# Macaron block: routed expert layer, top-k attention, second routed expert layer

A Trainium2 kernel in raw Bass, and a series of changes to it. Each change is traced through the code, then its result is given.

The kernel takes 32 tiles of 128 tokens, in 8 steps of 4 tiles, through a routed expert layer, attention and a second routed expert layer. It is written as one instruction stream per engine, ordered by semaphores, several of which `CREDITS` starts above zero. Pool scatters each step's normalised rows, two copies per token, to `xs` with 8 indirect stores out of a ring of `zz` buffers. Expert blocks of 128 rows are then loaded by SP, multiplied on TensorE with ScalarE and VectorE between, and stored by Pool from 12 slots of `yb` to `yt` at the row numbers in `idx`. `Weave` places the parts of these blocks among each engine's other work, and Pool puts iotas into `still` between indirect stores as pauses.

## The inputs

The reference program's inputs, by name, type and shape:

~~~text
L0_attn_x: float32 [8, 512, 128]
L0_attn_Wq: float32 [128, 128]
L0_attn_bq: float32 [128]
L0_attn_Wk: float32 [128, 128]
L0_attn_bk: float32 [128]
L0_attn_Wv: float32 [128, 128]
L0_attn_bv: float32 [128]
L0_attn_gamma: float32 [128]
L0_attn_beta: float32 [128]
L0_ffn_ln_gamma: float32 [128]
L0_ffn_ln_beta: float32 [128]
L0_ffn_router_w: float32 [8, 128]
L0_ffn_gate_up_w: float32 [8, 768, 128]
L0_ffn_down_w: float32 [8, 128, 384]
L0_ffn_shared_gate_up_w: float32 [256, 128]
L0_ffn_shared_down_w: float32 [128, 128]
~~~

## The kernel

This version passes the check below. Parts that the changes do not touch are left out, as marked.

~~~python
import itertools
from collections import namedtuple
from contextlib import ExitStack
import concourse.bass as bass
from concourse import mybir
F32 = mybir.dt.float32
BF16 = mybir.dt.bfloat16
I32 = mybir.dt.int32
ALU = mybir.AluOpType
ACT = mybir.ActivationFunctionType
AX_X = mybir.AxisListType.X
P = 128
D = 128
NT = 32
TB = 4
STEPS = 8
GROUPS = ((3, 3, 2), (7, 1))
LISTS = ((2, 3, 6, 8), (3, 5, 6, 7, 8))
NG = sum(len(g) for g in GROUPS)
FIRST_CHAINS = (0, 1, 2, 3, 5, 8)
LATE = (3,)
EMPTY_AT = ()
RING, XRING = STEPS, 4
NE = 8
FF = 384
FC = FF // P
XW = D + 1
RESULTS = 2 * NT * P
YB = 12
PAUSE, PAUSE_BEHIND_COPY = 460, 230
EPS = 1e-5
SCALE = 128 ** -0.5
SLOPE = 0.01
TAKEN = -3.0e38
TAKEN_BELOW = -2.9e38
RSQRT_SEED = float(0x5F3759DF)
KTOP = 32
NSTEP = 3
def sums(counts):
    return tuple(itertools.accumulate(counts, initial=0))
SPARE = NE - 1
Phase = namedtuple("Phase", "layer group steps at lo hi blocks first last")
def phases():
    group = 0
    for layer in range(2):
        for lo, end in itertools.pairwise(sums(GROUPS[layer])):
            listed, at = 0, lo
            for to in (n for n in LISTS[layer] if lo < n <= end):
                last = to == end
                upto = 2 * TB * (to - lo) + (SPARE if last else -SPARE)
                yield Phase(layer, group, end - lo, at, lo, to, upto - listed, at == lo, last)
                listed, at = upto, to
            group += 1
PHASE = tuple(phases())
PHASES = len(PHASE)
FLUSHES = sums(p.last for p in PHASE)
FIRST = sums(p.blocks for p in PHASE)
STEPS_OF = tuple(p.steps for p in PHASE if p.last)
REGION = tuple(TB * n * P + P for n in STEPS_OF)
ROWS = tuple(NE * r + SPARE * P for r in REGION)
ROW0 = sums(ROWS)
GROUP_ROWS = -(-ROW0[-1] // NG)
MOST_B = max(p.blocks for p in PHASE)
Turn = namedtuple("Turn", "a A J p mixed searched routed")
def turns():
    searched = [[None] * EMPTY_AT.count(s) + [s] for s in range(STEPS)]
    a = [None, None, *itertools.chain(*searched), None, None]
    of = [(a[n], a[n - 1], a[n - 2], None if n + 1 == len(a) or a[n + 1] in LATE else a[n + 1]) for n in range(2, len(a))]
    for n, t in enumerate(of):
        yield Turn(*t, *(sum(u[k] is not None for u in of[:n + 1]) for k in (1, 0, 2)))
TURNS = tuple(turns())
ALONE = (0,) + LATE
LAST_G = STEPS_OF[-1]
RUNS = (0, FIRST[len(LISTS[0])], FIRST[-1])
WEAVE = {
    "sp": """
        8 3 2 14 2 2 8 5 35 z1 8 50 z1 7 26 z2 58 5 10 2 4 60 4 2 z1 6 z1 2 z1 3 z6""",
    "pe": """
        z4 1 2 1 1 z1 1 2 z4 1 3 3 z1 2 4 2 9 z1 1 4 2 4 z1 1 4 3 4 z1 2 4 2 4 z1 2 106 3 z1 3 z1 17 3 z1 3 3 3 4 12 3 z1 3 6 1 7 12 4 3 8 z1 21 3 z1 3 z1 3 4
        7 z2 1 z1 3 4 z1 4 z1 3 4 11 1 z1 1 z1 1 1 z5 3 1 3 z1 1 3 4 z1 3 z1 3 4 12 1 z1 1 z1 3 4 z1 4 z1 3 2 8 z2 2 z2 2 19 4 3 6 z1 23 4 3 2 z2""",
    "act": """
        z11 1 2 1 z4 2 2 z6 1 z4 1 5 3 3 z4 6 3 z4 1 4 3 z4 1 6 3 1 11 4 66 z3 3 2 z1 3 9 z3 3 3 z5 1 2 3 9 z3 3 3 z5 3 z4 1 5 10 z3 3 3 2 z4 1 z3 17 z3 3 3
        z1 2 z1 2 5 z8 3 z1 1 z1 2 z8 6 z1 3 8 z8 2 1 1 z1 1 z8 1 z2 1 z7 2 z1 2 z1 1 2 z8 5 z1 3 9 z8 3 z1 1 z1 2 z8 6 z1 3 7 z14 2 1 10 z3 4 3 3 z4 15 2 1
        z1 3 3 3 7 5 6""",
    "dve": """
        z51 1 z3 1 z1 1 z6 1 z14 1 z7 1 z2 1 z1 1 z68 2 z9 1 z7 1 z13 1 z9 1 z4 1 z1 1 z10 1 z14 1 z13 2 z4 1 z1 1 z10 1 z10 1 z4 1 z1 1 z5 1 z2 18 z3 1 z5 1
        z4 1 z7 1 z11 1 1 z1 1 z3 1 z2 1 z3 1 z9 1 z8 1 z11 1 z4 1 z4 1 z3 1 z3 1 z3 1 z7 1 z13 1 1 1 z4 1 z4 1 z7 1 z6 1 z3 1 z9 1 z17 1 z12 1 z3 1 1 z5 1
        z12 1 z3 1 z3 1 z1 1 z6 1 z5 1 z8 1 z13 1 z28 1 z3 1 z4 1 z5 1 z7 1 z7 1 1 z89 2 z9 1 z32 1 z3 1 z4 1 z4 1 z8 1 z3 1 z4 1 z13 1 z40 1 1 1 z5 1 z6 1
        z46 1 z17 1 z2 1 z4 1 z10 1 z2 1 1 z23 1 z1 1 z19 1 1 z2 1 z14 4 z25 1 z16 2 z5 2 z2 30 z7 2 z7 2 z7 3 z7 2 z7 1 z7 1 z8""",
    "pool": """
        z20 1 1 z2 1 z1 1 z2 2 2 z2 4 z1 2 z1 2 z1 3 2 z1 1 z1 2 z1 2 1 1 2 z1 2 2 2 2 z1 4 4 4 4 4 3 5 z1 2 4 4 4 2 2 z1 28 18 6 z1 4 z1 4 z1 2 2 z1 6 8 z1 2
        2 z2 2 1 z2 1 z8 6 4 z1 2 2 2 z2 2 2 z1 6 z1 2 2 1 z5 1 z2 1 5 z1 2 4 2 z1 8 z1 2 2 4 2 z1 1 5 z3 2 6 3 5 z1 4 4""",
}
VALUES, AFTER, AFTER_LATE, PICKS, SHARED, SHARED_LATE = 9, 13, 12, 19, 26, 31
def block_parts(ahead=True):
    for e in range(NE):
        yield e, 4
    for lo, hi in itertools.pairwise(RUNS):
        down = lo
        if ahead:
# ... lines 101 to 116 left out
class Weave:
    def __init__(self, name, kinds, make, ahead=True):
        counts = [[0] * int(w[1:]) if w[0] == "z" else [int(w)] for w in WEAVE[name].split()]
        self.counts = itertools.chain(*counts)
        self.parts = (p for p in block_parts(ahead) if p[1] in kinds)
        self.make = make
    def __call__(self):
        for _ in range(next(self.counts)):
            self.make(*next(self.parts))
    def rest(self):
        assert next(self.counts, None) is None
        for p in self.parts:
            self.make(*p)
def macaron(nc, x, wq, bq, wk, bk, wv, bv, ga, ba, gf, bf, rw, guw, dnw, sguw, sdnw, out, xs, yt):
    ctx = ExitStack()
    with ctx:
        def sb(name, shape, dt=F32):
            return ctx.enter_context(nc.sbuf_tensor(name, shape, dt))
        def sem(name):
            return ctx.enter_context(nc.semaphore(name))
        def bank(name):
            return ctx.enter_context(nc.psum_tensor(name, [P, TB, P], F32))
# ... lines 139 to 145 left out
        def ff(t):
            return t[:, 0:FC, :].rearrange("p c f -> p (c f)")
# ... lines 148 to 154 left out
        blk_row = sb("blk_row", [P, MOST_B])
        result_no = sb("result_no", [P, NT, 2], I32)
        pads = sb("pads", [P, NE + SPARE, XW])
        ga_b, ba_b, bv_b = (sb(n, [P, D]) for n in ("ga_b", "ba_b", "bv_b"))
# ... lines 159 to 175 left out
        mv = sb("mv", [P, NT, 2])
        var_e = sb("var_e", [P, NT])
        rstd = sb("rstd", [P, NT])
        nw_t = sb("nw_t", [P, NT])
        nmr = sb("nmr", [P, NT])
        zz = [sb(f"zz{n}", [P, TB, 2, XW]) for n in range(RING)]
        nz_t = sb("nz_t", [P, TB, P])
        sel = sb("sel", [P, 2 * TB + 1, NE], BF16)
        pos = sb("pos", [P, TB, NE])
        r8 = sb("r8", [P, TB, NE])
        r8b = sb("r8b", [P, TB, NE])
        r16 = sb("r16", [P, 2, TB, NE])
        f4 = sb("f4", [P, TB])
        s_idx = [sb(f"s_idx{n}", [P, 2, TB], I32) for n in range(RING)]
        sg = sb("sg", [P, TB * P])
        sh = sb("sh", [P, TB, P])
        yg = [sb(f"yg{n}", [P, TB, 2, D]) for n in range(2)]
        raw_gu_row = raw_gu[:].rearrange("p e c d -> p (e c d)")
        ends_of_yg = sums([TB * 2 * D] * LAST_G)
        yg_last = [raw_gu_row[:, lo:lo + TB * 2 * D].rearrange("p (t c d) -> p t c d", c=2, d=D) for lo in ends_of_yg[:-1]]
        blocks_at = sums([ends_of_yg[-1], 4 * FF, YB * D])[1:]
        h_t = raw_gu_row[:, blocks_at[0]:blocks_at[1]].rearrange("p (k f) -> p k f", k=4)
        yb = raw_gu_row[:, blocks_at[1]:blocks_at[2]].rearrange("p (k d) -> p k d", k=YB)
        xn = [sb(f"xn{n}", [P, TB, D]) for n in range(XRING)]
        xn_t = sb("xn_t", [P, TB, P])
        q_t = sb("q_t", [P, TB, P])
        k_t = sb("k_t", [P, TB, P])
        v = sb("v", [P, TB, D])
        sc = sb("sc", [P, TB, P])
        top = sb("top", [P, TB, KTOP])
        wk_s = sb("wk_s", [P, TB, P])
        nmax = sb("nmax", [P, TB])
        ex = sb("ex", [P, TB, P])
        pr = sb("pr", [P, TB, P])
        psum_p = sb("psum_p", [P, TB])
        rinv = sb("rinv", [P, TB])
        pr_t = sb("pr_t", [P, TB, P])
        o = sb("o", [P, TB, D])
        rr = sb("rr", [P, TB, D])
        rn = sb("rn", [P, TB, D])
        gt = sb("gt", [P, NT, NE])
        g4 = sb("g4", [P, 6, NT])
        cnt = sb("cnt", [P, NE], I32)
        full = sb("full", [P, NE], I32)
        nbk = sb("nbk", [P, NE])
        more = sb("more", [P, NE])
        skip = sb("skip", [P, NE])
        skip_of = sb("skip_of", [P, NE])
        lead = sb("lead", [P, 1])
        listed = sb("listed", [P, NE + 1])
        bend = sb("bend", [P, NE])
        upto = sb("upto", [P, NE + 1])
        cmpb = sb("cmpb", [P, MOST_B, NE])
        cmpb2 = sb("cmpb2", [P, MOST_B, NE])
        be = sb("be", [P, MOST_B])
        bs = sb("bs", [P, MOST_B])
        tab_w = sb("tab_w", [P, FIRST[-1]], I32)
        tab_r = sb("tab_r", [P, FIRST[-1]], I32)
        ends = sb("ends", [P, NG * NE], I32)
        xin = sb("xin", [P, 4, XW])
        idx = sb("idx", [P, YB], I32)
        ws = raw_dn[:].rearrange("p (k e) f -> p k (e f)", k=4)
        x_t = sb("x_t", [P, 2, P])
        sil = sb("sil", [P, 3, FF])
        still = sb("still", [P, 2, PAUSE], I32)
        ld_f, ld_c, ld_sm, ld_qkv, ld_dn = (sem(n) for n in ("ld_f", "ld_c", "ld_sm", "ld_qkv", "ld_dn"))
        ld_gu = [sem(f"ld_gu{n}") for n in range(2)]
        ld_x = [sem(f"ld_x{n}") for n in range(len(FIRST_CHAINS) - 1)]
        cst, pc, pad_z = sem("cst"), sem("pc"), sem("pad_z")
        wt_ps, wt_a, wt_v, wq_ps, wq_v = (sem(n) for n in ("wt_ps", "wt_a", "wt_v", "wq_ps", "wq_v"))
        bn1, ag1, bn2, ag2, bn3, ag3, nw, nw2, nd = (sem(n) for n in ("bn1", "ag1", "bn2", "ag2", "bn3", "ag3", "nw", "nw2", "nd"))
        z_done, ids = sem("z_done"), sem("ids")
        nzT_ps, nzT_sb, lg_ps, lg_sb = (sem(n) for n in ("nzT_ps", "nzT_sb", "lg_ps", "lg_sb"))
        shG, shU, sg_done, shh, shD, xr_done = (sem(n) for n in ("shG", "shU", "sg_done", "shh", "shD", "xr_done"))
        rc, sel_done, pf_ps = (sem(n) for n in ("rc", "sel_done", "pf_ps"))
        scat = [sem(f"scat{n}") for n in range(RING)]
        tl, tl_e, bl, ended, tab, gts, run0, padded = (
            sem(n) for n in ("tl", "tl_e", "bl", "ended", "tab", "gts", "run0", "padded"))
        cb = sem("cb")
        yld = [sem(f"yld{n}") for n in range(2)]
        yld_last = [[sem(f"yld_last{n}_{h}") for h in range(2)] for n in range(LAST_G)]
        xn_done, xnT_ps, xnT_sb, q_ps, q_sb, k_ps, k_sb, v_ps, v_sb = (
            sem(n) for n in ("xn_done", "xnT_ps", "xnT_sb", "q_ps", "q_sb", "k_ps", "k_sb", "v_ps", "v_sb"))
        s_ps, sc_sb, tk, nm_done, ex_done, pr_done, ri_done, prT_ps, prT_sb, o_ps = (
            sem(n) for n in ("s_ps", "sc_sb", "tk", "nm_done", "ex_done", "pr_done", "ri_done", "prT_ps", "prT_sb", "o_ps"))
        o_sb = sem("o_sb")
        lr_done, rr_done, rn_done, rg_done, x2_done = (sem(n) for n in ("lr_done", "rr_done", "rn_done", "rg_done", "x2_done"))
        out_st, spare, rested = sem("out_st"), sem("spare"), sem("rested")
        passed = {e: sem(f"passed_{n}") for e, n in (
            (nc.vector.engine, "dve"), (nc.gpsimd.engine, "pool"), (nc.sync.engine, "sp"))}
        xin_ld = [sem(f"xin_ld{k}") for k in range(4)]
        ws_ld = [sem(f"ws_ld{k}") for k in range(4)]
        yst = [sem(f"yst{k}") for k in range(YB)]
        xT_ps, xT_sb, g_ps, u_ps, sil_done, h_done, y_ps, y_sb, idx_cp = (
            sem(n) for n in ("xT_ps", "xT_sb", "g_ps", "u_ps", "sil_done", "h_done", "y_ps", "y_sb", "idx_cp"))
        CREDITS = [(xT_ps, 4), (idx_cp, 4), (xT_sb, 3), (g_ps, 5), (u_ps, 4), (sil_done, 4), (h_done, 5),
                   (y_ps, 8), (y_sb, 6), (shh, 1), (xr_done, 1), (prT_sb, 1), (pr_done, TB), (ex_done, TB),
                   (nm_done, 1), (o_ps, 1), (o_sb, 1), (v_sb, 1), (x2_done, 1), (rn_done, TB), (cb, 2 * 2 * TB)]
        ctx.enter_context(nc.allow_low_precision(reason="rows' numbers are whole and below 2**24, exact in float32"))
        block = ctx.enter_context(nc.Block())
        N_NW = 3 + 3 * NSTEP
        FIRST_NORMS = len(FIRST_CHAINS) - 1
        ROUTE_AT, AFTER_AT = TB, 2 * TB
        N_PICK = 11
        N_ROWS = 4
        N_RC = N_PICK + N_ROWS
        N_TOP = 2 * TB * (KTOP // 8)
        N_SCAT = 2 * TB * 16
        N_CB = 2 * TB
        def apart(eng):
            eng.sem_inc(passed[eng.engine], 1)
        chain_alone, chain_at, rows_before = {}, {}, {}
        c, n_x, n_z = FIRST_NORMS, 0, STEPS
        def alone(p):
            nonlocal c, n_x
            rows_before[c], chain_alone[p] = (n_x, n_z), c
            c, n_x = c + 1, n_x + 1
        for s, f in enumerate(TURNS):
            if f.a in ALONE:
                alone(f.a)
            if f.p is not None or f.J is not None:
                rows_before[c], chain_at[s] = (n_x, n_z), c
                c, n_x, n_z = c + 1, n_x + (f.p is not None), n_z + (f.J is not None)
        ps_us = (ps_u, ps_h)
        def stored_by(B, k):
            return 16 * len(range(k, B, YB))
        def last_results(eng, n, h):
            tile, k = (PHASE[-1].lo + n) * TB, h * (TB // 2)
            rows = yt[2 * P * (tile + k):2 * P * (tile + k + TB // 2)].rearrange("(t p c) d -> p t c d", p=P, c=2)
            eng.dma_start(yg_last[n][:, k:k + TB // 2], rows).then_inc(yld_last[n][h], 16)
        def last_output(eng, n, h):
            tile = (PHASE[-1].lo + n) * TB + h * (TB // 2)
            eng.wait_ge(cb, (STEPS + PHASE[-1].lo + n) * N_CB + 2 * N_CB + (h + 1) * TB)
            eng.dma_start(out[tile:tile + TB // 2].rearrange("t p d -> p t d"), xres[:, tile:tile + TB // 2, :]).then_inc(out_st, 16)
        @block.sync
        def _(sp):
            for s, n in CREDITS:
                sp.sem_inc(s, n)
            def tokens(lo, hi, s):
                sp.dma_start(xres[:, lo:hi, :], x[lo:hi].rearrange("t p d -> p t d")).then_inc(s, 16)
            chains = list(itertools.pairwise(FIRST_CHAINS))
            for n, (lo, hi) in enumerate(chains[:3]):
                tokens(lo * TB, hi * TB, ld_x[n])
            sp.wait_ge(ld_sm, 16 * 3)
            half = NE // 2
            sp.dma_start(raw_gu[:, 0:half], guw[0:half].rearrange("e (c p) d -> p e c d", p=P)).then_inc(ld_gu[0], 16)
            sp.dma_start(raw_dn[:], dnw.rearrange("e p f -> p e f")).then_inc(ld_dn, 16)
            for n, (lo, hi) in enumerate(chains[3:], 3):
                tokens(lo * TB, hi * TB, ld_x[n])
                if n == 3:
                    sp.dma_start(raw_gu[:, half:], guw[half:].rearrange("e (c p) d -> p e c d", p=P)).then_inc(ld_gu[1], 16)
            def fill_spare(g):
                at = ROW0[g] + NE * REGION[g]
                sp.dma_start(xs[at:at + SPARE * P].rearrange("(s p) d -> p s d", p=P), pads[:, NE:, :]).then_inc(spare, 16)
                turn()
            rows, offs = {}, {}
            def several(table, at, n, most):
                _, r = nc.values_load_multi_w_load_instructions(table[0:1, bass.ds(at, n)], [mybir.EngineType.SP], min_val=0, max_val=most,
                                                                skip_runtime_bounds_check_because="the tables are made on the chip from counts within these bounds")
                return r
            def bisect(B):
                return sum(B >= f for f in FIRST) - 1
            def begin(ph):
                sp.wait_ge(tab, ph + 1)
                apart(sp)
                if PHASE[ph].last:
                    sp.wait_ge(padded, FLUSHES[ph + 1] * (16 * NE))
                    apart(sp)
                    sp.wait_ge(spare, 16 * (PHASE[ph].group + 1))
                    apart(sp)
                for J in range(PHASE[ph].at, PHASE[ph].hi):
                    R = PHASE[ph].layer * STEPS + J
                    sp.wait_ge(scat[R % RING], (R // RING + 1) * N_SCAT)
                    apart(sp)
            def read(B, table, regs, most):
                many = min(4, FIRST[bisect(B) + 1] - B)
                regs.update(enumerate(several(table, B, many, most), B))
            def slot(B, part):
                k = B % 4
                ph = bisect(B)
                if part == 0:
                    if B == 0:
                        sp.wait_ge(wt_a, 1 + 2 * NE)
                        sp.wait_ge(wt_v, 1 + NE)
                    if B == FIRST[ph]:
                        begin(ph)
                        read(B, tab_r, rows, ROW0[-1] - P)
                    sp.wait_ge(idx_cp, B + 1)
                    sp.dma_start(xin[:, k, :], xs[bass.ds(rows.pop(B), P), :]).then_inc(xin_ld[k], 16)
                else:
                    if B == FIRST[ph]:
                        read(B, tab_w, offs, (NE - 1) * FF)
                    sp.wait_ge(u_ps, B + 1)
                    sp.dma_start(ws[:, k, :], gu_t[:].rearrange("p e f -> p (e f)")[:, bass.ds(offs.pop(B) * 2, 2 * FF)]).then_inc(ws_ld[k], 16)
                    if (B - FIRST[ph]) % 4 == 2 and B + 2 < FIRST[ph + 1]:
                        read(B + 2, tab_r, rows, ROW0[-1] - P)
                        read(B + 2, tab_w, offs, (NE - 1) * FF)
            turn = Weave("sp", (0, 1), slot, ahead=False)
            def fill_all(g):
                sp.wait_ge(ended, g + 1)
# ... lines 376 to 381 left out
            def stored(ph):
                for B in range(FIRST[ph + 1], FIRST[ph + 1] + YB):
                    sp.wait_ge(yst[B % YB], stored_by(FIRST[ph + 1], B % YB))
                    apart(sp)
            def results_of(tile):
                return yt[2 * P * tile:2 * P * (tile + TB)].rearrange("(t p c) d -> p t c d", p=P, c=2)
# ... lines 388 to 392 left out
            def output(C, tile):
                sp.wait_ge(cb, C * N_CB + 3 * N_CB)
                sp.dma_start(out[tile:tile + TB].rearrange("t p d -> p t d"), xres[:, tile:tile + TB, :]).then_inc(out_st, 16)
                turn()
            sp.wait_ge(pad_z, 1)
# ... lines 398 to 414 left out
            F = PHASE[-1].lo
# ... lines 416 to 420 left out
            for n in range(LAST_G):
                last_output(sp, n, 0)
            sp.wait_ge(out_st, 16 * (STEPS + LAST_G))
            for k in range(YB):
                sp.wait_ge(yst[k], stored_by(FIRST[-1], k))
        @block.tensor
        def _(pe):
# ... lines 428 to 441 left out
            def prefixes_read(done):
                if done:
                    pe.wait_ge(rc, (done - 1) * N_RC + (N_PICK + 2))
# ... lines 445 to 452 left out
            def mix(A):
                pe.wait_ge(prT_sb, A + 2)
                pe.wait_ge(v_sb, A + 2)
                for k in range(TB):
                    t = pe.matmul(w1[:, k, :], pr_t[:, k, :], v[:, k, :], start=True, stop=True)
                t.then_inc(o_ps, 1)
            def turn_x(n, scored, done):
# ... lines 460 to 475 left out
            def queries(p):
                pe.wait_ge(wq_v, 1)
                pe.wait_ge(xnT_sb, p + 1)
                pe.matmul(w0[:], wq_t, xn_t[:], start=True, stop=True).then_inc(q_ps, 1)
            def keys(p, R, done):
                pe.wait_ge(v_sb, p + 1)
# ... lines 482 to 484 left out
                else:
                    prefixes_read(done)
                pe.matmul(w1[:], wk_t, xn_t[:], start=True, stop=True).then_inc(k_ps, 1)
            def logits(R):
                pe.wait_ge(nzT_sb, R + 1)
                for k in range(TB):
                    t = pe.matmul(ps_lg[:, k, :], nz_t[:, k, :], rw_t[:], start=True, stop=True)
                t.then_inc(lg_ps, 1)
            def values(a, done):
# ... lines 494 to 496 left out
                for k in range(TB):
                    t = pe.matmul(w1[:, k, :], xn_t[:, k, :], wv_t, start=True, stop=True)
                t.then_inc(v_ps, 1)
            def scores(a, done):
# ... lines 501 to 503 left out
                for k in range(TB):
                    t = pe.matmul(w0[:, k, :], q_t[:, k, :], k_t[:, k, :], start=True, stop=True)
                t.then_inc(s_ps, 1)
            def shared_up(R, a, p):
# ... lines 508 to 515 left out
                if a is None and p is None:
                    prefixes_read(R)
                pe.matmul(w0[:], sg_t, nz_t[:], start=True, stop=True).then_inc(shG, 1)
                pe.matmul(w1[:], su_t, nz_t[:], start=True, stop=True).then_inc(shU, 1)
            def prefixes(R, listed):
                pe.wait_ge(sel_done, R + 1)
                pe.wait_ge(shh, R + 2)
                pe.wait_ge(lg_sb, listed)
                pe.matmul(ps_pf, upper[:], sel[:, TB:, :], start=True, stop=False)
                for n in range(1, TB + 1):
                    t = pe.matmul(ps_pf, ones[:], sel[:, TB - n:2 * TB + 1 - n, :], start=False, stop=(n == TB))
                t.then_inc(pf_ps, 1)
            def shared_down(R):
                pe.wait_ge(shh, R + 2)
                for k in range(TB):
                    t = pe.matmul(w0[:, k, :], sh[:, k, :], sd_t, start=True, stop=True)
                t.then_inc(shD, 1)
            def expert(e):
# ... lines 534 to 548 left out
            def weights(B):
                return pe.value_load(tab_w[0:1, bass.ds(B, 1)], min_val=0, max_val=(NE - 1) * FF)
            def slot(B, part):
                k4, k = B % 4, B % 2
                if part == 4:
                    expert(B)
                elif part == 0:
                    if B == 0:
                        pe.wait_ge(wt_a, 1 + 2 * NE)
                        pe.wait_ge(wt_v, 1 + NE)
                    pe.wait_ge(xT_sb, B + 3)
                    pe.wait_ge(xin_ld[k4], (B - k4) * 4 + 16)
                    pe.transpose(ps_x[:, 0, :], xin[:, k4, 0:D], ident[:]).then_inc(xT_ps, 1)
                elif part == 1:
                    pe.wait_ge(xT_sb, B + 4)
                    pe.wait_ge(sil_done, B + 3)
                    pe.wait_ge(ws_ld[k4], (B - k4) * 4 + 16)
                    for c in range(FC):
                        t = pe.matmul(ps_g[k][:, c, :], ws[:, k4, c * P:(c + 1) * P], x_t[:, k, :], start=True, stop=True)
                    t.then_inc(g_ps, 1)
                elif part == 2:
                    pe.wait_ge(h_done, B + 4)
                    for c in range(FC):
                        t = pe.matmul(ps_us[k][:, c, :], ws[:, k4, FF + c * P:FF + (c + 1) * P], x_t[:, k, :], start=True, stop=True)
                    t.then_inc(u_ps, 1)
                    held[B] = weights(B)
                else:
                    off = held.pop(B)
                    pe.wait_ge(h_done, B + 6)
                    pe.wait_ge(y_sb, B + 6)
                    dn = dn_t[:].rearrange("p e f -> p (e f)")
                    for c in range(FC):
                        t = pe.matmul(ps_y[:, 0, :], h_t[:, k4, c * P:(c + 1) * P], dn[:, bass.ds(off + c * D, D)],
                                      start=(c == 0), stop=(c == FC - 1))
                    t.then_inc(y_ps, 1)
# ... lines 584 to 600 left out
            for f in TURNS:
# ... lines 602 to 604 left out
                R = None if J is None else STEPS + J
# ... lines 606 to 649 left out
        def _(act):
# ... lines 651 to 686 left out
            def first_rows(R):
                norm_z(R, R * TB, R * TB, max(n for n in range(FIRST_NORMS) if FIRST_CHAINS[n] <= R))
            def turn_p(A):
                act.wait_ge(prT_ps, A + 1)
                act.copy(pr_t[:], w1[:]).then_inc(prT_sb, 1)
# ... lines 692 to 699 left out
            def turn_x(a):
                act.wait_ge(xnT_ps, a + 1)
                act.copy(xn_t[:], w0[:]).then_inc(xnT_sb, 1)
            def turn_z(R):
                act.wait_ge(nzT_ps, R + 1)
                act.activation(nz_t[:], w1[:], ACT.Identity, bias=bf_c[:], scale=gf_c[:]).then_inc(nzT_sb, 1)
            def queries(a):
                act.wait_ge(q_ps, a + 1)
                act.activation(q_t[:], w0[:], ACT.Identity, bias=bq_c[:]).then_inc(q_sb, 1)
            def keys(a):
                act.wait_ge(k_ps, a + 1)
                act.activation(k_t[:], w1[:], ACT.Identity, bias=bk_c[:]).then_inc(k_sb, 1)
            def logits(R, tile):
                act.wait_ge(lg_ps, R + 1)
                act.copy(lg_all[:, bass.ds(tile, TB), :], ps_lg).then_inc(lg_sb, 1)
# ... lines 715 to 726 left out
            def shared(R):
                act.wait_ge(shG, R + 1)
                act.wait_ge(shh, R + 1)
                act.activation(sg[:], w0[:].rearrange("p t d -> p (t d)"), ACT.Silu).then_inc(sg_done, 1)
# ... lines 731 to 736 left out
            def gates_of_layer(n):
                for k, count in ((0, 1), (1, 7)):
                    act.wait_ge(tl, n * 9 + count)
                    t, s = ((gt[:], gt[:]), (g4[:, 4, :], g4[:, 3, :]))[k]
                    act.activation(t, s, ACT.Exp).then_inc(tl_e, 1)
                    turn()
            def slot(B, part):
                k4, k = B % 4, B % 2
                if part == 4:
                    expert(B)
                elif part == 0:
                    act.wait_ge(xT_ps, B + 5)
                    act.wait_ge(u_ps, B + 3)
                    act.activation(x_t[:, k, :], ps_x[:, 0, :], ACT.Identity, bias=bf_c[:], scale=gf_c[:]).then_inc(xT_sb, 1)
                elif part == 1:
                    act.wait_ge(g_ps, B + 6)
                    act.wait_ge(h_done, B + 3)
                    act.activation(sil[:, B % 3, :], ff(ps_g[k]), ACT.Silu).then_inc(sil_done, 1)
                else:
                    act.wait_ge(y_ps, B + 9)
                    ky = B % YB
                    if B >= YB:
                        act.wait_ge(yst[ky], stored_by(B, ky))
                    act.copy(yb[:, ky, :], ps_y[:, 0, :]).then_inc(y_sb, 1)
# ... lines 761 to 834 left out
        def _(dve):
            dve.memset(pads[:, :, 0:D], 0.0).then_inc(pad_z, 1)
            def expert(e):
                use = 3 * e + 1
                dve.wait_ge(wt_ps, 2 + use)
                dve.tensor_copy(gu_t[:, e, FF:2 * FF], ff(weight_banks[use % len(weight_banks)])).then_inc(wt_v, 1)
            def row(t):
                return t.rearrange("p t d -> p (t d)")
            def res(tile, k):
                return row(xres[:, bass.ds(tile + k, 1), :])
# ... lines 845 to 859 left out
            def stats_before(a, tile):
                dve.wait_ge(cb, a * N_CB + 3 * N_CB)
                apart(dve)
                stats(lambda k: res(tile, k), 0, bn1, ag1, a * TB, turn)
            def stats_after(A):
                dve.wait_ge(rr_done, A + 1)
                apart(dve)
                stats(lambda k: rr[:, k, :], AFTER_AT, bn2, ag2, A * TB, turn)
            def stats_route(R, A, tile):
                dve.wait_ge(x2_done, A + 2)
                apart(dve)
                stats(lambda k: res(tile, k), ROUTE_AT, bn3, ag3, R * TB, turn)
            N_NORM = 2 + 3 * NSTEP
            def newton(n, chain, at, lo, mid, hi):
# ... lines 874 to 885 left out
                if n == 1:
                    u = dve.tensor_scalar(y.bitcast(I32), w.bitcast(I32), -0.5, RSQRT_SEED, ALU.mult, ALU.add)
                elif n % 3 == 2:
                    u = dve.scalar_tensor_tensor(t, y, -0.5, y, ALU.mult, ALU.mult)
# ... lines 890 to 896 left out
            def centre(lo, hi, done):
                dve.scalar_tensor_tensor(nmr[:, lo:hi], mv[:, lo:hi, 0], -1.0, rstd[:, lo:hi], ALU.mult, ALU.mult).then_inc(done, 1)
# ... lines 899 to 905 left out
            def first_stats(R):
                if R in FIRST_CHAINS:
                    dve.wait_ge(ld_x[FIRST_CHAINS.index(R)], 16)
                stats(lambda k: res(R * TB, k), R * TB, bn3, ag3, R * TB, turn)
# ... lines 910 to 916 left out
            def bc(t):
                return t.rearrange("p (t o) -> p t o", o=1).broadcast_to([P, TB, NE])
            def tokens(t):
                return t.rearrange("p (o e) -> p o e", o=1).broadcast_to([P, TB, NE])
# ... lines 921 to 981 left out
                def link(ins):
                    chained(ins)
                    turn()
# ... lines 985 to 999 left out
            def region(g):
                return row(region0[:, bass.ds(g, 1), :])
            def region_ends(g):
                dve.tensor_copy(ends[:, bass.ds(g * NE, NE)], run[:]).then_inc(ended, 1)
            links_of_lists = [0]
            def block_list(ph):
# ... lines 1006 to 1008 left out
                def link(ins):
                    chained(ins)
                    turn()
                bn = blk_no[:, 0:nb].rearrange("p (b o) -> p b o", o=1).broadcast_to([P, nb, NE])
                def every(t):
                    return t.rearrange("p (o e) -> p o e", o=1).broadcast_to([P, nb, NE])
# ... lines 1015 to 1031 left out
                link(dve.tensor_reduce(be[:, 0:nb], cmpb[:, 0:nb, :], AX_X, ALU.add))
                dve.tensor_scalar(tab_w[:, at], be[:, 0:nb], float(NE - 1), float(FF), ALU.min, ALU.mult).then_inc(tab, 1)
                turn()
                if not f.last:
                    link(dve.tensor_scalar(upto[:, 1:NE + 1], bend[:], float(nb), None, ALU.min))
                    if f.first:
                        link(dve.tensor_tensor(listed[:, 0:NE], upto[:, 1:NE + 1], upto[:, 0:NE], ALU.subtract))
# ... lines 1039 to 1053 left out
            def start_group(g):
                dve.tensor_copy(run[:], region(g)).then_inc(run0, 1)
                dve.wait_ge(run0, g + 1)
            def combine(C, n, tile):
                dve.wait_ge(yld[n], (C - n) * 8 + 16)
                join(C, yg[n], tile)
# ... lines 1060 to 1066 left out
            def joined(y, tile, c, k):
                dve.scalar_tensor_tensor(res(tile, k), y[:, k, c, :], gates[:, c, bass.ds(tile + k, 1)],
                                         res(tile, k), ALU.mult, ALU.add).then_inc(cb, 1)
            def last_joins(n, h):
                J = PHASE[-1].lo + n
# ... lines 1072 to 1122 left out
            def slot(B, part):
                if part == 4:
                    expert(B)
                    return
                k4, k = B % 4, B % 2
                dve.wait_ge(u_ps, B + 5)
                dve.wait_ge(sil_done, B + 5)
                dve.wait_ge(y_ps, B + 5)
                dve.tensor_tensor(h_t[:, k4, :], sil[:, B % 3, :], ff(ps_us[k]), ALU.mult).then_inc(h_done, 1)
# ... lines 1132 to 1176 left out
            def before(p):
                combine(p, p % 2, p * TB)
                stats_before(p, p * TB)
# ... lines 1180 to 1191 left out
                after = AFTER if a is not None else AFTER_LATE
                if R is not None:
                    stats_route(R, Jr, rt)
                def between(m):
                    if m <= N_NORM and s in chain_at:
                        norms(m, chain_at[s], p, R)
                    if m == VALUES and a is not None:
                        values(a)
                    if m == after and A is not None:
                        leaky(A, A % XRING)
                    if m == after + 1 and A is not None:
                        stats_after(A)
                    if after + 2 <= m <= after + 2 + N_NORM and A is not None:
                        norms_after(m - (after + 2), A)
                    if PICKS <= m <= PICKS + N_PICK and R is not None:
                        pick(m - PICKS, R, rt)
                    if m == (SHARED if a is not None else SHARED_LATE) and R is not None:
                        shared(R)
                    turn()
                if a is not None:
                    search(a, between)
                    probabilities(a)
                else:
                    for m in range(N_TOP):
                        between(m)
                if R is not None:
                    for m in range(N_ROWS):
                        rows(m, R, s_idx[R % RING], rt)
                    shared_joins(R, rt)
                if Jr is not None:
                    after_step(1, Jr)
            gates_of_layer(1)
            dve.wait_ge(gts, 2)
            for J in range(PHASE[-1].lo):
                combine(STEPS + J, J % 2, J * TB)
            turn.rest()
            for n in range(LAST_G):
                for h in range(2):
                    last_joins(n, h)
        @block.gpsimd
        def _(pool):
            pool.memset(upto[:], 0.0)
            pool.memset(listed[:], 0.0)
            pool.memset(sel[:], 0.0).then_inc(pc, 1)
            pool.memset(one_f[:], 1.0).then_inc(pc, 1)
            pool.memset(ones[:], 1.0).then_inc(pc, 1)
            pool.wait_ge(pc, 3)
            pool.affine_select(out=ident[:], in_=one_f[:], compare_op=ALU.is_equal, fill=0.0, base=0,
                               pattern=[[-1, P]], channel_multiplier=1)
            pool.affine_select(out=upper[:], in_=ones[:], compare_op=ALU.is_ge, fill=0.0, base=-1,
                               pattern=[[1, P]], channel_multiplier=-1)
            def count(t, pattern, base=0, rows=0):
                return pool.iota(t, pattern=pattern, base=base, channel_multiplier=rows, allow_small_or_imprecise_dtypes=True)
            count(first_w[:], [[-1, NE]], NE)
            for g in range(NG):
                count(region0[:, g, :], [[REGION[g], NE]], ROW0[g])
            count(blk_row[:], [[P, MOST_B]])
            count(blk_no[:], [[1, MOST_B]])
            count(result_no[:], [[2 * P, NT], [1, 2]], 0, 2)
            count(pads[:, :, D].bitcast(I32), [[P, NE + SPARE]], RESULTS, 1).then_inc(pc, 1)
            pool.wait_ge(pc, 4)
            pool.nop().then_inc(cst, 1)
            def wide(t):
                return t[:].rearrange("p (o d) -> p o d", o=1).broadcast_to([P, TB, D])
            rests = itertools.count()
            columns = 0
            def apart_in_time():
                nonlocal columns
                if columns:
                    n = next(rests)
                    if n >= 2:
                        pool.wait_ge(rested, n - 1)
                    pool.iota(still[:, n % 2, 0:columns], pattern=[[1, columns]], base=0, channel_multiplier=0).then_inc(rested, 1)
                columns = PAUSE
            def copied():
                nonlocal columns
                columns = min(columns, PAUSE_BEHIND_COPY)
            def number(R, n, tile):
                pool.wait_ge(rc, R * N_RC + N_RC)
                apart(pool)
                pool.tensor_copy(zz[n][:, :, :, D].bitcast(I32), result_no[:, tile:tile + TB, :]).then_inc(ids, 1)
                pool.wait_ge(ids, R + 1)
                apart(pool)
                copied()
            def scatter(n, turn=lambda: None):
                for k in range(TB):
                    for c in range(2):
                        apart_in_time()
                        pool.indirect_dma_start(xs, bass.IndirectOffsetOnAxis(s_idx[n][:, c, k:k + 1], 0),
                                                zz[n][:, k, c, :], None).then_inc(scat[n], 16)
                        turn()
            def attended(A, tile):
                nonlocal columns
                pool.wait_ge(rn_done, A * TB + 2 * TB)
                pool.tensor_tensor(rn[:], rn[:], wide(ga_b), ALU.mult).then_inc(rg_done, 1)
                pool.wait_ge(rg_done, A * 2 + 1)
                pool.tensor_tensor(rn[:], rn[:], wide(ba_b), ALU.add).then_inc(rg_done, 1)
                pool.wait_ge(rg_done, A * 2 + 2)
                xr = xres[:, bass.ds(tile, TB), :]
                pool.tensor_tensor(xr, xr, rn[:], ALU.add).then_inc(x2_done, 1)
                columns = 0
                turn()
            def slot(B, part):
                k4, ky = B % 4, B % YB
                if part == 0:
                    pool.wait_ge(xT_ps, B + 5)
                    if B >= YB:
                        pool.wait_ge(yst[ky], stored_by(B, ky))
                    apart(pool)
                    pool.tensor_copy(idx[:, ky:ky + 1], xin[:, k4, D:D + 1].bitcast(I32)).then_inc(idx_cp, 1)
                    copied()
                else:
                    apart_in_time()
                    pool.wait_ge(y_sb, B + 7)
                    pool.wait_ge(idx_cp, B + 5)
                    apart(pool)
                    pool.indirect_dma_start(yt, bass.IndirectOffsetOnAxis(idx[:, ky:ky + 1], 0),
                                            yb[:, ky, :], None).then_inc(yst[ky], 16)
            turn = Weave("pool", (0, 3), slot)
            for R in range(STEPS):
                number(R, R % RING, R * TB)
                turn()
                scatter(R % RING, turn)
            pool.wait_ge(ld_c, 16 * 5)
            for a, A, J, *_ in TURNS:
                if A is not None:
                    attended(A, A * TB)
                if J is not None:
                    number(STEPS + J, J % RING, J * TB)
                    turn()
                    scatter(J % RING, turn)
            turn.rest()
def kernel(L0_attn_x, L0_attn_Wq, L0_attn_bq, L0_attn_Wk, L0_attn_bk, L0_attn_Wv, L0_attn_bv, L0_attn_gamma,
           L0_attn_beta, L0_ffn_ln_gamma, L0_ffn_ln_beta, L0_ffn_router_w, L0_ffn_gate_up_w, L0_ffn_down_w,
           L0_ffn_shared_gate_up_w, L0_ffn_shared_down_w):
    import numpy as np
    import concourse.bacc as bacc
    from concourse.bass_utils import run_bass_kernel_spmd
    nc = bacc.Bacc("TRN2", target_bir_lowering=False, num_devices=1)
    given = dict(x=np.ascontiguousarray(L0_attn_x).reshape(NT, P, D), wq=L0_attn_Wq, bq=L0_attn_bq, wk=L0_attn_Wk,
                 bk=L0_attn_bk, wv=L0_attn_Wv, bv=L0_attn_bv, ga=L0_attn_gamma, ba=L0_attn_beta, gf=L0_ffn_ln_gamma,
                 bf=L0_ffn_ln_beta, rw=L0_ffn_router_w, guw=L0_ffn_gate_up_w, dnw=L0_ffn_down_w,
                 sguw=L0_ffn_shared_gate_up_w, sdnw=L0_ffn_shared_down_w)
    arrays = {f"in_{n}": np.ascontiguousarray(a) for n, a in given.items()}
    args = [nc.dram_tensor(n, a.shape, mybir.dt.from_np(a.dtype), kind="ExternalInput").ap() for n, a in arrays.items()]
    out = nc.dram_tensor("out", (NT, P, D), F32, kind="ExternalOutput").ap()
    xs = nc.dram_tensor("rows", (NG * GROUP_ROWS, XW), F32).ap()
    yt = nc.dram_tensor("results", (RESULTS + (NE + SPARE) * P, D), F32).ap()
    macaron(nc, *args, out, xs, yt)
    r = run_bass_kernel_spmd(nc, [arrays], core_ids=[0])
    return r.results[0]["out"].reshape(L0_attn_x.shape)
~~~

## The check

Each version is built for the chip and then run in the instruction-level simulator with its race detector on. The run must end, and the outputs must be finite and agree with the reference within bounds. A version can fail by a data race (a PSUM bank conflict among them), a semaphore race, a deadlock, NaN or inf, wrong values, a read of memory that it has not written, or a refusal by the build. The simulator fills memory that was never written with NaN and refuses most reads of bytes that still belong to an earlier tile.

## Change 1, to the kernel above

~~~diff
--- before.py
+++ after.py
@@ -1272,7 +1272,6 @@
                 pool.tensor_copy(zz[n][:, :, :, D].bitcast(I32), result_no[:, tile:tile + TB, :]).then_inc(ids, 1)
                 pool.wait_ge(ids, R + 1)
                 apart(pool)
-                copied()
             def scatter(n, turn=lambda: None):
                 for k in range(TB):
                     for c in range(2):
@@ -1299,9 +1298,7 @@
                         pool.wait_ge(yst[ky], stored_by(B, ky))
                     apart(pool)
                     pool.tensor_copy(idx[:, ky:ky + 1], xin[:, k4, D:D + 1].bitcast(I32)).then_inc(idx_cp, 1)
-                    copied()
                 else:
-                    apart_in_time()
                     pool.wait_ge(y_sb, B + 7)
                     pool.wait_ge(idx_cp, B + 5)
                     apart(pool)
~~~

The change drops both calls of `copied()` and the `apart_in_time()` ahead of the `yt` store in `slot`, leaving pauses only in `scatter`. Two things are to be checked: whether the waits on `y_sb`, `idx_cp` and `yst` alone order each `yt` store against the accesses to `idx` and `yb`, and whether `rested` still orders any two iotas that write the same half of `still`.

`slot` part 0 writes `idx[:, ky:ky + 1]` and raises `idx_cp`; ScalarE writes `yb[:, ky, :]` and raises `y_sb`. `CREDITS` starts the two at 4 and 6, so `pool.wait_ge(idx_cp, B + 5)` and `pool.wait_ge(y_sb, B + 7)` each count B + 1 writes, blocks 0 to B. Against reuse, both writers wait from B = 12 on for `yst[ky]` at `stored_by(B, ky)`, which is 16 * (B // 12): the full 16 of every earlier store from that slot. The pause entered none of these counts, so each store stays ordered both ways.

With `copied()` uncalled, `columns` is 0 or 460. At 0, `apart_in_time` draws no number, so n equals the iotas already issued. Iota n from 2 on waits for `rested` at n - 1. The Trainium skill's GPSIMD Engine Reference has each core take instructions in turn and completion need all eight cores, so n - 1 increments are iotas 0 to n - 2. Iota n - 2 is the last writer of half `n % 2`, and n increments are already queued, so the wait ends.

Verdict: it passes the check.

Result: the version passed the check.

## Change 2, on top of change 1

~~~diff
--- before.py
+++ after.py
@@ -27,7 +27,6 @@
 XW = D + 1
 RESULTS = 2 * NT * P
 YB = 12
-PAUSE, PAUSE_BEHIND_COPY = 460, 230
 EPS = 1e-5
 SCALE = 128 ** -0.5
 SLOPE = 0.01
@@ -237,7 +236,7 @@
         ws = raw_dn[:].rearrange("p (k e) f -> p k (e f)", k=4)
         x_t = sb("x_t", [P, 2, P])
         sil = sb("sil", [P, 3, FF])
-        still = sb("still", [P, 2, PAUSE], I32)
+        still = sb("still", [P, 350], I32)
         ld_f, ld_c, ld_sm, ld_qkv, ld_dn = (sem(n) for n in ("ld_f", "ld_c", "ld_sm", "ld_qkv", "ld_dn"))
         ld_gu = [sem(f"ld_gu{n}") for n in range(2)]
         ld_x = [sem(f"ld_x{n}") for n in range(len(FIRST_CHAINS) - 1)]
@@ -260,7 +259,7 @@
             sem(n) for n in ("s_ps", "sc_sb", "tk", "nm_done", "ex_done", "pr_done", "ri_done", "prT_ps", "prT_sb", "o_ps"))
         o_sb = sem("o_sb")
         lr_done, rr_done, rn_done, rg_done, x2_done = (sem(n) for n in ("lr_done", "rr_done", "rn_done", "rg_done", "x2_done"))
-        out_st, spare, rested = sem("out_st"), sem("spare"), sem("rested")
+        out_st, spare = sem("out_st"), sem("spare")
         passed = {e: sem(f"passed_{n}") for e, n in (
             (nc.vector.engine, "dve"), (nc.gpsimd.engine, "pool"), (nc.sync.engine, "sp"))}
         xin_ld = [sem(f"xin_ld{k}") for k in range(4)]
@@ -1253,19 +1252,8 @@
             pool.nop().then_inc(cst, 1)
             def wide(t):
                 return t[:].rearrange("p (o d) -> p o d", o=1).broadcast_to([P, TB, D])
-            rests = itertools.count()
-            columns = 0
             def apart_in_time():
-                nonlocal columns
-                if columns:
-                    n = next(rests)
-                    if n >= 2:
-                        pool.wait_ge(rested, n - 1)
-                    pool.iota(still[:, n % 2, 0:columns], pattern=[[1, columns]], base=0, channel_multiplier=0).then_inc(rested, 1)
-                columns = PAUSE
-            def copied():
-                nonlocal columns
-                columns = min(columns, PAUSE_BEHIND_COPY)
+                pool.iota(still[:], pattern=[[1, 350]], base=0, channel_multiplier=0)
             def number(R, n, tile):
                 pool.wait_ge(rc, R * N_RC + N_RC)
                 apart(pool)
@@ -1275,12 +1263,11 @@
             def scatter(n, turn=lambda: None):
                 for k in range(TB):
                     for c in range(2):
-                        apart_in_time()
                         pool.indirect_dma_start(xs, bass.IndirectOffsetOnAxis(s_idx[n][:, c, k:k + 1], 0),
                                                 zz[n][:, k, c, :], None).then_inc(scat[n], 16)
+                        apart_in_time()
                         turn()
             def attended(A, tile):
-                nonlocal columns
                 pool.wait_ge(rn_done, A * TB + 2 * TB)
                 pool.tensor_tensor(rn[:], rn[:], wide(ga_b), ALU.mult).then_inc(rg_done, 1)
                 pool.wait_ge(rg_done, A * 2 + 1)
@@ -1288,7 +1275,6 @@
                 pool.wait_ge(rg_done, A * 2 + 2)
                 xr = xres[:, bass.ds(tile, TB), :]
                 pool.tensor_tensor(xr, xr, rn[:], ALU.add).then_inc(x2_done, 1)
-                columns = 0
                 turn()
             def slot(B, part):
                 k4, ky = B % 4, B % YB
@@ -1304,6 +1290,7 @@
                     apart(pool)
                     pool.indirect_dma_start(yt, bass.IndirectOffsetOnAxis(idx[:, ky:ky + 1], 0),
                                             yb[:, ky, :], None).then_inc(yst[ky], 16)
+                    apart_in_time()
             turn = Weave("pool", (0, 3), slot)
             for R in range(STEPS):
                 number(R, R % RING, R * TB)
~~~

The change makes every pause a fixed 350-column iota into a single `still`, issued after each indirect store, and removes `rested` and the `columns` bookkeeping. Two things are to be checked: whether successive iotas into the same bytes of `still` are ordered as the check requires, and whether no remaining code uses `rested`, `rests`, `columns`, `copied` or the pause constants.

In `scatter` each store is now followed by `pool.iota(still[:], pattern=[[1, 350]], base=0, channel_multiplier=0)`, which carries no `then_inc`. At R = 0, `number` waits on `ids`, which covers its `tensor_copy` into `zz`. Behind that wait and `apart(pool)` the queue holds the store for k = 0, c = 0, an iota, the store for c = 1, an iota. The `turn()` between them adds nothing, because the `"pool"` list opens with `z20`.

Both iotas write all 350 columns of `still`, the same 1400 bytes in each partition, and no wait stands between them. The wait on `ids` precedes the first, so the second write is unordered against it under the check. A chip would not be harmed: the Trainium skill's GPSIMD Engine Reference has each core finish its share of its own 16 partitions before starting the next instruction, and both iotas write equal values.

The names are consistent: `rested`, `rests`, `columns`, `copied` and the constants leave together with their printed uses. The data race on `still` remains.

Verdict: it fails with a data race.

Result: the version failed with a data race.

~~~text
RaceCondition: Single-core race (core 0)
WRITE(still) without proper synchronization with prior op WRITE(still) which is Pool instruction #25, but this WRITE is only synchronized with Pool instructions through #23.
Prior Instruction I-17612 :  PL Iota out=[dt.int32@still_set:[[350, 128], [1, 350]]] pattern=[[1, 350]] base=0 channel_multiplier=0 
Current Instruction I-17616 :  PL Iota out=[dt.int32@still_set:[[350, 128], [1, 350]]] pattern=[[1, 350]] base=0 channel_multiplier=0 
~~~

## Change 3, on top of change 1

~~~diff
--- before.py
+++ after.py
@@ -27,7 +27,6 @@
 XW = D + 1
 RESULTS = 2 * NT * P
 YB = 12
-PAUSE, PAUSE_BEHIND_COPY = 460, 230
 EPS = 1e-5
 SCALE = 128 ** -0.5
 SLOPE = 0.01
@@ -237,7 +236,6 @@
         ws = raw_dn[:].rearrange("p (k e) f -> p k (e f)", k=4)
         x_t = sb("x_t", [P, 2, P])
         sil = sb("sil", [P, 3, FF])
-        still = sb("still", [P, 2, PAUSE], I32)
         ld_f, ld_c, ld_sm, ld_qkv, ld_dn = (sem(n) for n in ("ld_f", "ld_c", "ld_sm", "ld_qkv", "ld_dn"))
         ld_gu = [sem(f"ld_gu{n}") for n in range(2)]
         ld_x = [sem(f"ld_x{n}") for n in range(len(FIRST_CHAINS) - 1)]
@@ -1253,19 +1251,6 @@
             pool.nop().then_inc(cst, 1)
             def wide(t):
                 return t[:].rearrange("p (o d) -> p o d", o=1).broadcast_to([P, TB, D])
-            rests = itertools.count()
-            columns = 0
-            def apart_in_time():
-                nonlocal columns
-                if columns:
-                    n = next(rests)
-                    if n >= 2:
-                        pool.wait_ge(rested, n - 1)
-                    pool.iota(still[:, n % 2, 0:columns], pattern=[[1, columns]], base=0, channel_multiplier=0).then_inc(rested, 1)
-                columns = PAUSE
-            def copied():
-                nonlocal columns
-                columns = min(columns, PAUSE_BEHIND_COPY)
             def number(R, n, tile):
                 pool.wait_ge(rc, R * N_RC + N_RC)
                 apart(pool)
@@ -1275,12 +1260,10 @@
             def scatter(n, turn=lambda: None):
                 for k in range(TB):
                     for c in range(2):
-                        apart_in_time()
                         pool.indirect_dma_start(xs, bass.IndirectOffsetOnAxis(s_idx[n][:, c, k:k + 1], 0),
                                                 zz[n][:, k, c, :], None).then_inc(scat[n], 16)
                         turn()
             def attended(A, tile):
-                nonlocal columns
                 pool.wait_ge(rn_done, A * TB + 2 * TB)
                 pool.tensor_tensor(rn[:], rn[:], wide(ga_b), ALU.mult).then_inc(rg_done, 1)
                 pool.wait_ge(rg_done, A * 2 + 1)
@@ -1288,7 +1271,6 @@
                 pool.wait_ge(rg_done, A * 2 + 2)
                 xr = xres[:, bass.ds(tile, TB), :]
                 pool.tensor_tensor(xr, xr, rn[:], ALU.add).then_inc(x2_done, 1)
-                columns = 0
                 turn()
             def slot(B, part):
                 k4, ky = B % 4, B % YB
~~~

The change removes the pauses altogether: `apart_in_time`, `copied`, `columns`, `still` and the two constants go, while the semaphore `rested` stays declared. Two things are to be checked: whether `rc`, `ids`, `y_sb`, `idx_cp` and `yst` order every indirect store's operands without any time between stores, and whether no remaining code in `scatter`, `attended` or `slot` refers to a removed name.

The deleted code holds one wait, `pool.wait_ge(rested, n - 1)`, and the deleted iota makes the matching increment; the pair ordered iotas on `still` and counted no operand. `number` waits for `rc` at R * 15 + 15, the 11 picks and 4 rows of routing step R, copies the row numbers into column D of `zz[n]`, and waits for `ids` at R + 1, the copies issued so far. The 8 stores of `scatter` lie behind both waits. In `slot`, credits of 6 and 4 make `y_sb` at B + 7 and `idx_cp` at B + 5 mean B + 1 writes each. Rewriting slot `ky` of `idx` or `yb` needs `yst[ky]` at 16 * (B // 12). These are counts of completions, whatever the spacing of the stores.

`scatter` loses its single call of `apart_in_time()`, and `attended` loses both `nonlocal columns` and `columns = 0`. In the version it starts from, `number` and `slot` call neither helper. Definitions and uses leave together, and `rested` stays a declared semaphore at zero that holds nothing back.

Verdict: it passes the check.

Result: the version passed the check.

## Change 4, on top of change 3

~~~diff
--- before.py
+++ after.py
@@ -236,6 +236,7 @@
         ws = raw_dn[:].rearrange("p (k e) f -> p k (e f)", k=4)
         x_t = sb("x_t", [P, 2, P])
         sil = sb("sil", [P, 3, FF])
+        still = sb("still", [P, 2, 200], I32)
         ld_f, ld_c, ld_sm, ld_qkv, ld_dn = (sem(n) for n in ("ld_f", "ld_c", "ld_sm", "ld_qkv", "ld_dn"))
         ld_gu = [sem(f"ld_gu{n}") for n in range(2)]
         ld_x = [sem(f"ld_x{n}") for n in range(len(FIRST_CHAINS) - 1)]
@@ -1251,6 +1252,12 @@
             pool.nop().then_inc(cst, 1)
             def wide(t):
                 return t[:].rearrange("p (o d) -> p o d", o=1).broadcast_to([P, TB, D])
+            rests = itertools.count()
+            def apart_in_time():
+                n = next(rests)
+                if n >= 2:
+                    pool.wait_ge(rested, n - 1)
+                pool.iota(still[:, n % 2, :], pattern=[[1, 200]], base=0, channel_multiplier=0).then_inc(rested, 1)
             def number(R, n, tile):
                 pool.wait_ge(rc, R * N_RC + N_RC)
                 apart(pool)
@@ -1286,6 +1293,7 @@
                     apart(pool)
                     pool.indirect_dma_start(yt, bass.IndirectOffsetOnAxis(idx[:, ky:ky + 1], 0),
                                             yb[:, ky, :], None).then_inc(yst[ky], 16)
+                    apart_in_time()
             turn = Weave("pool", (0, 3), slot)
             for R in range(STEPS):
                 number(R, R % RING, R * TB)
~~~

The change adds a 200-column iota into alternating halves of a new `still` after each `yt` store in `slot`, counted by `rested`. Two things are to be checked: whether the wait for `rested` at `n - 1` covers the iota that last wrote the same half of `still`, and whether that wait can always be met by iotas already issued on the same queue.

Every call of `apart_in_time` draws one n and issues one iota, so n equals the iotas issued before it. Iota n writes `still[:, n % 2, :]`, 200 int32 values or 800 bytes per partition, and raises `rested` by 1 on completion; `rested` is absent from `CREDITS` and starts at 0. Iotas 0 and 1 take different halves without a wait. From n = 2 on the queue waits for `rested` at n - 1. The Trainium skill's GPSIMD Engine Reference has each core start an instruction once its share of the one before is done, and completion need all eight cores. Iotas therefore complete in order, and a count of n - 1 means iotas 0 to n - 2. Iota n - 2 has the parity of n; iota n - 1 writes the other 800 bytes.

The wait before iota n asks for n - 1 increments, and n iotas stand ahead of it on the same queue. Iota 2 needs one of two, iota 3 two of three, and each needed iota lies ahead of the wait it satisfies. No wait on `rested` depends on an instruction behind it.

Verdict: it passes the check.

Result: the version passed the check.

## Change 5, on top of change 3

~~~diff
--- before.py
+++ after.py
@@ -236,6 +236,7 @@
         ws = raw_dn[:].rearrange("p (k e) f -> p k (e f)", k=4)
         x_t = sb("x_t", [P, 2, P])
         sil = sb("sil", [P, 3, FF])
+        still = sb("still", [P, 2, 350], I32)
         ld_f, ld_c, ld_sm, ld_qkv, ld_dn = (sem(n) for n in ("ld_f", "ld_c", "ld_sm", "ld_qkv", "ld_dn"))
         ld_gu = [sem(f"ld_gu{n}") for n in range(2)]
         ld_x = [sem(f"ld_x{n}") for n in range(len(FIRST_CHAINS) - 1)]
@@ -1251,6 +1252,12 @@
             pool.nop().then_inc(cst, 1)
             def wide(t):
                 return t[:].rearrange("p (o d) -> p o d", o=1).broadcast_to([P, TB, D])
+            rests = itertools.count()
+            def apart_in_time():
+                n = next(rests)
+                if n >= 2:
+                    pool.wait_ge(rested, n - 1)
+                pool.iota(still[:, n % 2, :], pattern=[[1, 350]], base=0, channel_multiplier=0).then_inc(rested, 1)
             def number(R, n, tile):
                 pool.wait_ge(rc, R * N_RC + N_RC)
                 apart(pool)
@@ -1286,12 +1293,16 @@
                     apart(pool)
                     pool.indirect_dma_start(yt, bass.IndirectOffsetOnAxis(idx[:, ky:ky + 1], 0),
                                             yb[:, ky, :], None).then_inc(yst[ky], 16)
+                    if in_turns:
+                        apart_in_time()
             turn = Weave("pool", (0, 3), slot)
+            in_turns = False
             for R in range(STEPS):
                 number(R, R % RING, R * TB)
                 turn()
                 scatter(R % RING, turn)
             pool.wait_ge(ld_c, 16 * 5)
+            in_turns = True
             for a, A, J, *_ in TURNS:
                 if A is not None:
                     attended(A, A * TB)
~~~

The change adds a 350-column iota into alternating halves of a new `still` after those `yt` stores that `slot` issues once `in_turns` is true. Two things are to be checked: whether the count in `rests` and the wait on `rested` order every two iotas sharing a half of `still`, and whether `in_turns` is bound in the enclosing scope before `slot` first reads it.

`next(rests)` runs only inside `apart_in_time`, and each call issues one iota, so a store that skips the pause leaves no gap in the numbering. Iota n fills `still[:, n % 2, :]`, 350 int32 values or 1400 bytes per partition, and raises `rested` by 1 from 0. From n = 2 on, `pool.wait_ge(rested, n - 1)` stands before it. By the Trainium skill's GPSIMD Engine Reference each core takes its instructions in turn and completion needs all eight cores, so n - 1 increments are iotas 0 to n - 2. The last writer of the same half is iota n - 2, and n iotas are already queued, so the wait is both sufficient and reachable.

`slot` reads `in_turns` from the enclosing Pool function when it is called. `Weave("pool", (0, 3), slot)` stores `slot` as `self.make` without calling it. `in_turns = False` follows it, before the first `turn()` in the loop over R, and `in_turns = True` comes before the loop over `TURNS` and `turn.rest()`. Every call of `slot` finds the name bound.

Verdict: it passes the check.

Result: the version passed the check.
